# A change to a kernel

A Trainium2 kernel in raw Bass. Each change is traced through the code before it is run; then its result is given, and at the end why.

## The inputs

From the reference program:

~~~python
kernel_name = 'mk_adaln_d1_jaxref_r8_9651f8'
~~~

The reference program's inputs, by name, type and shape:

~~~text
L0_attn_x: float32 [16, 256, 128]
L0_attn_Wq: float32 [128, 128]
L0_attn_bq: float32 [128]
L0_attn_Wk: float32 [128, 128]
L0_attn_bk: float32 [128]
L0_attn_Wv: float32 [128, 128]
L0_attn_bv: float32 [128]
L0_attn_Wo: float32 [128, 128]
L0_attn_bo: float32 [128]
L0_attn_W1: float32 [128, 512]
L0_attn_b1: float32 [512]
L0_attn_W2: float32 [512, 128]
L0_attn_b2: float32 [128]
L0_attn_g1: float32 [128]
L0_attn_beta1: float32 [128]
L0_attn_g2: float32 [128]
L0_attn_beta2: float32 [128]
L0_ffn_W_r: float32 [128, 128]
L0_ffn_W_k: float32 [128, 128]
L0_ffn_W_v: float32 [128, 128]
L0_ffn_mu_r: float32 [128]
L0_ffn_mu_k: float32 [128]
L0_c: float32 [16, 128]
L0_wmod: float32 [128, 768]
~~~

## The kernel

This version passes the check below. Parts that the changes do not touch are left out, as marked.

~~~python
from contextlib import ExitStack
import numpy as np
import concourse.bass as bass
from concourse import mybir
F32 = mybir.dt.float32
ALU = mybir.AluOpType
ACT = mybir.ActivationFunctionType
S, L, D = 16, 256, 128
NC = L // 128
H, DH = 16, 8
FF = 4
EPS_ATTN = 1e-6
EPS_LN = 1e-5
WARM = 6
G1, BETA1, MU, B1, BQ, B2, G2, BETA2, BO, COLS = (S + i for i in (0, 1, 2, 4, 8, 9, 10, 11, 12, 15))
CA, CB, SAMCA, SB, MOVE, KEEP, FIRST, SHIFT, ROW, KINDS = 0, 1, 2, 3, 4, 6, 8, 10, 11, 12
G_ROW, GB_ROW, GATE_ROW = range(3)
R_W, K_W = range(2)
DIRECT = 2
BV_PARTS = ((2, 8), (8, 16))
GM_PARTS = ((0, 2), (2, 6), (6, 11), (11, 16))
X_PARTS = ((0, 1), (1, 2), (2, 4), (4, 8), (8, 16))
LAST = S - 1
def build(nc, a, out, scratch):
    with ExitStack() as ctx:
        def sb(name, shape, dt=F32):
            return ctx.enter_context(nc.sbuf_tensor(name, shape, dt))
        def sem(name):
            return ctx.enter_context(nc.semaphore(name))
        banks = [ctx.enter_context(nc.psum_tensor(f"bank{i}", [128, 512], F32)) for i in range(8)]
# ... lines 31 to 54 left out
        raw_mod = sb("raw_mod", [128, 4 * S])
        warm = sb("warm", [128, 128])
        mod_rows = sb("mod_rows", [S, 3, D])
        bv_rows = sb("bv_rows", [S, D])
# ... lines 59 to 103 left out
        NORMS = ("n1", "ny", "z", "n3", "end")
# ... lines 105 to 121 left out
        cols_mm, bv_mm, bias_mm, b1_mm = map(sem, ("cols_mm", "bv_mm", "bias_mm", "b1_mm"))
        bq_mm, bq_ok, b1_ok = map(sem, ("bq_mm", "bq_ok", "b1_ok"))
        bias_rows_ok, kb_ok = sem("bias_rows_ok"), sem("kb_ok")
        cols_ok, bv_ok = sem("cols_ok"), sem("bv_ok")
# ... lines 126 to 149 left out
        def chunked(bank):
            return bank[:, 0:NC * D].rearrange("p (c d) -> p c d", c=NC)
        def steps(step):
            for t in range(S + 1):
                step(t)
        def live(s):
            return 0 <= s < S
        def draining(t):
            return t >= S
        def part_of(parts, s):
            return next(i for i, (first, end) in enumerate(parts) if first <= s < end)
        def gate_tile(s):
            return wv_gate[s % 4]
        def attention_bank(s):
            return banks[1] if s == LAST else banks[3]
        def hidden_bank(t):
            return banks[3] if draining(t) else banks[2] if t in (2, 3) else banks[6]
        def wait_x(eng, s):
            i = part_of(X_PARTS, s)
            if s < 4 or s == X_PARTS[i][0]:
                eng.wait_ge(x_in[i], 16)
        def need(eng, signal, count, most=S):
            count = min(count, most)
            if count > 0:
                eng.wait_ge(signal, count)
# ... lines 175 to 177 left out
            def load_x(i):
                first, end = X_PARTS[i]
                sp.dma_start(x_all[:, NC * first:NC * end, :], x_dram[:, NC * first:NC * end, :]).then_inc(x_in[i], 16)
# ... lines 181 to 189 left out
            def load_bv(i):
                first, end = BV_PARTS[i]
                sp.dma_start(bv_row[:, first:end, :],
                             scratch["bv"][first:end, :].unsqueeze(0).broadcast_to([128, end - first, D])).then_inc(bv_in[i], 16)
            def load_gm(i):
                first, end = GM_PARTS[i]
                sp.dma_start(gm_rows[:, first:end, :, :],
                             scratch["rows"][first:end, :, :].unsqueeze(0).broadcast_to([128, end - first, 3, D])).then_inc(
                                 gm_in[i], 16)
# ... lines 199 to 221 left out
        def _(act):
# ... lines 223 to 230 left out
            def n1_part(s, c):
                return nc.scalar.activation(n1[s % 2][:, c, :], x_all[:, NC * s + c, :], ACT.Identity,
                                            scale=rstd_n1[s % 2][:, c:c + 1], bias=shift_n1[s % 2][:, c:c + 1])
# ... lines 234 to 248 left out
            def raw_columns(i):
                act.wait_ge(cols_mm, 2 + i)
                k = 2 - 2 * i
                nc.scalar.activation(raw_mod[:, :].rearrange("p (k s) -> p k s", k=4)[:, k:k + 2, :],
                                     banks[1][:, :].rearrange("p (k r) -> p k r", k=4)[:, k:k + 2, 0:S],
                                     ACT.Copy).then_inc(raw_ok, 1)
            def mod_col(kind, s):
                return modT[:, kind, s:s + 1]
            def attention_turned(s):
                need(act, attT_mm, s + 1)
                nc.scalar.activation(attT[:, :], banks[0][:, 0:L], ACT.Copy).then_inc(attT_ok, 1)
            def keep_first(s):
                nc.scalar.activation(keepT[:, :, 0:1], modT[:, FIRST:FIRST + 2, s:s + 1], ACT.Copy)
            def keep(i, s):
                nc.scalar.activation(keepT[:, i, 1:L], banks[2][:, 0:L - 1], ACT.Identity, scale=mod_col(KEEP + i, s),
                                     bias=mod_col(SB, s)).then_inc((keep_ok, keepk_ok)[i], 1)
            def h_turned(s):
                need(act, y_mm, s - 1)
                need(act, hT_mm, s + 1)
                nc.scalar.activation(hT[s % 2][:, :], banks[0][:, 0:L], ACT.Identity, scale=mod_col(CA, s),
                                     bias=mod_col(SHIFT, s)).then_inc(hT_ok, 1)
            def x1_turned(s):
                need(act, x1T_mm, s + 1)
                nc.scalar.activation(x1T[:, :], banks[7][:, 0:L], ACT.Identity, scale=cols[:, G1:G1 + 1],
                                     bias=beta1_b2[:, :]).then_inc(x1T_ok, 1)
            def k_exponent(s):
                if s == 0:
                    act.wait_ge(k_mm, 1)
                need(act, kb_ok, s)
                source = kb[:, :, :] if s else chunked(banks[4])
                nc.scalar.activation(exp_k[:, :, :], source, ACT.Exp, bias=neg1[:, :]).then_inc(expk_ok, 1)
            def q_exponent(s):
                need(act, q_ok, s)
                need(act, q_mm, s + 1)
                nc.scalar.activation(exp_q[:, :], banks[5][:, 0:L], ACT.Exp, bias=bq_col[:, :])
            def q_relu():
                nc.scalar.activation(relu_q[:, :], banks[5][:, 0:L], ACT.Relu, bias=bq_col[:, :]).then_inc(expq_ok, 1)
            def hidden_out(s, f):
                if f % 2 == 0:
                    need(act, (w1a_mm, w1b_mm)[f // 2], s + 1)
                bank = hidden_bank(s + 2) if f >= 2 else banks[7]
                last = nc.scalar.activation(hid[:, f, :], bank[:, f % 2 * L:(f % 2 + 1) * L], ACT.Relu, bias=b1_cols[:, f:f + 1])
                if f % 2:
                    last.then_inc((hida_ok, hidb_ok)[f // 2], 1)
            def state_out(s):
                need(act, aks_mm, s + 1)
                nc.scalar.activation(a_sb[:, :], banks[3][:, 0:D], ACT.Copy).then_inc(a_ok, 1)
            def weights_of(s):
                act.wait_ge(wvo_loaded, 16)
                need(act, wvp_ok, s - 1 - DIRECT)
                nc.scalar.activation(wv_mod[s % 2][:, :], wv, ACT.Copy, scale=mod_col(CA, s)).then_inc(wvm_ok, 1)
            def first_steps():
                act.wait_ge(hT_mm, 1)
                nc.scalar.activation(hT[0][:, :], banks[0][:, 0:L], ACT.Identity, scale=mod_col(CA, 0),
                                     bias=shift_first[:, :]).then_inc(hT_ok, 1)
                n1_part(0, 1).then_inc(n1_ok, 1)
                k_exponent(0)
                act.wait_ge(bq_ok, 1)
                q_exponent(0)
                q_relu()
                state_out(0)
                act.wait_ge(cols_ok, 5)
                h_turned(1)
                raw_columns(0)
                k_exponent(1)
                q_exponent(1)
                raw_columns(1)
                attention_turned(0)
                state_out(1)
                q_relu()
                weights_of(2)
                h_turned(2)
                act.wait_ge(gates_turned, 1)
                nc.scalar.activation(mod_rows[:, :, :], banks[2][0:S, D:4 * D].rearrange("p (k d) -> p k d", k=3),
                                     ACT.Copy).then_inc(rows_ok, 1)
                q_exponent(2)
                q_relu()
                attention_turned(1)
                x1_turned(0)
                k_exponent(2)
                act.wait_ge(b1_ok, 1)
                for f in range(FF):
                    hidden_out(0, f)
                state_out(2)
                take_n1(3)
                weights_of(3)
            def step(t):
                sa, sb_, sd, sc = t, t - 1, t - 2, t - 4
                if t < 3:
                    if t == 0:
                        first_steps()
                    return
                if live(t):
                    h_turned(sa)
                x1_turned(sd)
                if live(t - 4):
                    need(act, mix_ok, sc)
                    need(act, h2T_mm, sc + 1)
                    if sc == 0:
                        act.wait_ge(shift_cols, 2)
                    keep_first(sc)
                    keep(R_W, sc)
                    keep(K_W, sc)
                if live(t):
                    k_exponent(sa)
                    q_exponent(sa)
                    q_relu()
                if draining(t):
                    hidden_out(sd, 0)
                    attention_turned(sb_)
                else:
                    attention_turned(sb_)
                    hidden_out(sd, 0)
                for f in range(1, FF):
                    hidden_out(sd, f)
                if live(t):
                    state_out(sa)
# ... lines 366 to 387 left out
            def squared_relu(bank, relu, square, part, relu_signal, signal, count):
                nc.scalar.activation(relu[:, part], bank[:, part], ACT.Relu).then_inc(relu_signal, 1)
                act.wait_ge(relu_signal, count)
                nc.scalar.activation(square[:, part], relu[:, part], ACT.Square).then_inc(signal, 1)
# ... lines 392 to 396 left out
            def hidden_of_last(f):
                act.wait_ge((w1a_mm, w1b_mm)[f // 2], S + f % 2)
                nc.scalar.activation(hid[:, f, :], banks[(7, 3, 0, 4)[f]][:, 0:L], ACT.Relu,
                                     bias=b1_cols[:, f:f + 1]).then_inc(hid_last, 1)
            def h2_of(s, tile, signal):
                act.wait_ge(h2T_mm, s + 1)
                nc.scalar.activation(tile[:, 1:1 + L], banks[2][:, 0:L], ACT.Identity, scale=mod_col(CB, s),
                                     bias=mod_col(SB, s)).then_inc(signal, 1)
            for f in range(FF):
                hidden_of_last(f)
            act.wait_ge(mixw_ok, 5)
            h2_of(s13, h2[2], h2_13_ok)
            act.wait_ge(shift_ok, LAST - 1)
            for c in range(NC):
                last = nc.scalar.activation(n3[:, c, :], x2[s14 % 3][:, c, :], ACT.Identity, scale=rstd["n3"][:, c:c + 1],
                                            bias=shift_n3[:, c:c + 1])
            last.then_inc(n3_ok, 1)
            act.wait_ge(kk_mm, s13 + 1)
            squared_relu(banks[0], relu_k, ksqT, whole, reluk_ok, ksq_ok, s13 + 1)
            h2_of(s14, h2[0], h2_ok[0])
            act.wait_ge(r_mm, s13 + 1)
            act.wait_ge(prod_ok, s13)
            nc.scalar.activation(tanh_r[:, :, :], chunked(banks[4]), ACT.Tanh, scale=0.5).then_inc(tanh_ok, 1)
            def h2_of_last(c):
                act.wait_ge(h2T_last[c], 1)
                nc.scalar.activation(h2[1][:, 1 + c * 128:1 + (c + 1) * 128], banks[(7, 3)[c]][:, 0:128], ACT.Identity,
                                     scale=mod_col(CB, LAST), bias=mod_col(SB, LAST)).then_inc(h2_ok[1], 1)
            def squared_relu_of_last(c):
                act.wait_ge(kk_last[c], 1)
                squared_relu(banks[(0, 2)[c]], relu_last, ksq_last, (c0, c1)[c], relu_last_ok[c], ksq_last_ok[c], 1)
            def tanh_of_last(c):
                act.wait_ge(r_last[c], 1)
                nc.scalar.activation(tanh_last[:, c, :], banks[(4, 1)[c]][:, c * D:(c + 1) * D], ACT.Tanh,
                                     scale=0.5).then_inc(tanh_last_ok[c], 1)
            h2_of_last(0)
            act.wait_ge(kk_mm, s14 + 1)
            act.wait_ge(v_mm, s13 + 1)
            squared_relu(banks[0], relu_k, ksqT, whole, reluk_ok, ksq_ok, s14 + 1)
            act.wait_ge(r_mm, s14 + 1)
            act.wait_ge(prod_ok, s14)
            nc.scalar.activation(tanh_r[:, :, :], chunked(banks[4]), ACT.Tanh, scale=0.5).then_inc(tanh_ok, 1)
            h2_of_last(1)
            squared_relu_of_last(0)
            tanh_of_last(0)
            squared_relu_of_last(1)
            tanh_of_last(1)
            act.wait_ge(out_last_ok[1], 1)
            act.dma_start(out_dram[LAST, :, 1, :], out_last[:, 1, :]).then_inc(stored_last[1], 16)
        @block.gpsimd
        def _(pool):
            nc.gpsimd.memset(one_pair[:, :], 1.0).then_inc(const_pool, 1)
            nc.gpsimd.memset(ident[:, :], 0.0).then_inc(const_pool, 1)
            headmask = mask[:, 0:D].rearrange("p (h d) -> p h d", h=H)
            nc.gpsimd.memset(mask[:, 0:D], 1.0).then_inc(const_pool, 1)
            pool.wait_ge(const_pool, 3)
            nc.gpsimd.affine_select(out=ident[:, :], in_=ident[:, :], compare_op=ALU.not_equal, fill=1.0, base=0,
                                    pattern=[[-1, 128]], channel_multiplier=1).then_inc(const_pool, 1)
            nc.gpsimd.affine_select(out=headmask, in_=headmask, compare_op=ALU.is_ge, fill=0.0,
                                    base=0, pattern=[[-DH, H], [0, DH]], channel_multiplier=1).then_inc(const_pool, 1)
            pool.wait_ge(const_pool, 5)
            nc.gpsimd.affine_select(out=headmask, in_=headmask, compare_op=ALU.is_ge, fill=0.0,
                                    base=DH - 1, pattern=[[DH, H], [0, DH]], channel_multiplier=-1).then_inc(const_pool, 1)
            for p in range(2):
                nc.gpsimd.memset(wv_plus[p][:, D:D + H], 1.0 / 128).then_inc(const_pool, 1)
            pool.wait_ge(const_pool, 6)
            nc.gpsimd.tensor_copy(mask[:, D:D + H], headmask[:, :, 0]).then_inc(const_pool, 1)
            pool.wait_ge(const_dve, 4)
            def norm_scale(name, count):
                need(pool, mv_ok[name], count)
                nc.gpsimd.tensor_tensor(vare[name][:, :], mv[name][:, :, 1], eps[:, :], ALU.add).then_inc(vare_ok[name], 1)
                need(pool, vare_ok[name], count)
                dest = rstd_n1[(count - 1) % 2] if name == "n1" else rstd[name]
                if name == "n1":
                    need(pool, n1_ok, count - 2)
                if name == "n3":
                    need(pool, n3_ok, count - 1)
                nc.gpsimd.tensor_tensor(dest[:, :], vare[name][:, :], power[:, :], ALU.pow).then_inc(rstd_ok[name], 1)
            def first_scale(s):
                norm_scale("n1", s + 1)
                need(pool, rstd_ok["n1"], s + 1)
                nc.gpsimd.tensor_tensor(mean_r[:, :], mv["n1"][:, :, 0], rstd_n1[s % 2][:, :], ALU.mult).then_inc(mean_ok, 1)
                need(pool, mean_ok, s + 1)
                nc.gpsimd.tensor_tensor(shift_n1[s % 2][:, :], one_pair[:, :], mean_r[:, :], ALU.subtract).then_inc(shift_n1_ok, 1)
            def plus_row(s):
# ... lines 481 to 485 left out
                nc.gpsimd.tensor_tensor(wv_plus[s % 2][:, 0:D], wv_mod[s % 2][:, :], bv_row[:, s, :], ALU.add).then_inc(wvp_ok, 1)
            first_scale(0)
            def gate_parts():
                raw = raw_mod[:, 2 * S:4 * S].rearrange("p (k s) -> p k s", k=2)
                pool.wait_ge(raw_ok, 1)
                nc.gpsimd.tensor_scalar(gate_sign[:, :, :], raw, 0.0, 0.5, ALU.is_ge, ALU.subtract).then_inc(gate_ok, 1)
                pool.wait_ge(gate_ok, 1)
                nc.gpsimd.tensor_tensor(gate_size[:, :, :], gate_sign[:, :, :], raw, ALU.mult).then_inc(gate_ok, 1)
                pool.wait_ge(gate_ok, 2)
                nc.gpsimd.tensor_scalar(gate_pos[:, :, :], gate_size[:, :, :], 0.125, 4.0, ALU.max, ALU.mult).then_inc(gate_ok, 1)
            def gate_columns():
                pool.wait_ge(gate_ok, 3)
                nc.gpsimd.tensor_tensor(gates[:, :, :], gate_sign[:, :, :], gate_pos[:, :, :], ALU.mult).then_inc(gate_ok, 1)
                pool.wait_ge(gate_ok, 4)
                pool.wait_ge(cols_loaded, 16)
                nc.gpsimd.tensor_tensor(gate_cols[:, G_ROW:GB_ROW + 1, :], gates[:, 0:1, :].broadcast_to([128, 2, S]),
                                        cols[:, G2:G2 + 2].unsqueeze(2).broadcast_to([128, 2, S]), ALU.mult)
                nc.gpsimd.tensor_scalar(gate_cols[:, GATE_ROW, :], gates[:, 1, :], 0.5, None, ALU.mult).then_inc(gate_ok, 1)
            def gate_weights(s):
                need(pool, v_mm, s - 3)
                pool.wait_ge(gm_in[part_of(GM_PARTS, s)], 16)
                nc.gpsimd.tensor_tensor(gate_tile(s)[:, :], wvT, gm_rows[:, s, GATE_ROW, :], ALU.mult).then_inc(wvg_ok, 1)
            def x_plus_shift(s, tile):
                pool.wait_ge(gm_in[part_of(GM_PARTS, s)], 16)
                nc.gpsimd.tensor_tensor(tile[:, :, :], x_all[:, NC * s:NC * (s + 1), :],
                                        gm_rows[:, s, GB_ROW:GB_ROW + 1, :].broadcast_to([128, NC, D]),
                                        ALU.add).then_inc(xb_ok, 1)
            def take_out(s):
                need(pool, stored[s % 2], 16 * (s // 2), 16 * S)
                need(pool, prod_ok, s + 1)
                nc.gpsimd.tensor_tensor(out_sb[s % 2][:, :, :], x2[s % 3][:, :, :], prod[:, :, :], ALU.add).then_inc(out_ok, 1)
            def mixing_weights():
                pool.wait_ge(mix_loaded, 16)
                pool.wait_ge(cols_loaded, 16)
                nc.gpsimd.tensor_tensor(mix_now[:, :, :], mix_w[:, 0:2, :],
                                        cols[:, MU:MU + 2].unsqueeze(2).broadcast_to([128, 2, D]), ALU.mult).then_inc(mixw_ok, 1)
                pool.wait_ge(mixw_ok, 1)
                nc.gpsimd.tensor_tensor(mix_prev[:, :, :], mix_w[:, 0:2, :], mix_now[:, :, :],
                                        ALU.subtract).then_inc(mixw_ok, 1)
                for i in range(3):
                    nc.gpsimd.memset(h2[i][:, 0:1], 0.0).then_inc(mixw_ok, 1)
            def first_steps():
                first_scale(1)
                gate_parts()
                first_scale(2)
                gate_columns()
                norm_scale("ny", 1)
                mixing_weights()
                plus_row(2)
                first_scale(3)
                norm_scale("ny", 2)
                plus_row(3)
                x_plus_shift(0, xb)
                norm_scale("z", 1)
            def step(t):
                sa, sb_, sd, sp_, sc = t, t - 1, t - 2, t - 3, t - 4
                if t < 3:
                    if t == 0:
                        first_steps()
                    return
                if t == 3:
                    first_scale(4)
                if live(t - 4) and t < S:
                    if sc == 0:
                        pool.wait_ge(mix_loaded, 16)
                    gate_weights(sc)
                y_first = t == S
                if y_first:
                    gate_weights(LAST)
                    need(pool, x2_ok, sd)
                    x_plus_shift(sd, xb)
                    norm_scale("ny", sb_ + 1)
                if live(t - 3):
                    norm_scale("n3", sp_ + 1)
                if live(t - 1) and not y_first:
                    norm_scale("ny", sb_ + 1)
                if live(t + 2):
                    first_scale(sa + 2)
                if DIRECT <= t + 1 < S:
                    plus_row(t + 1)
                if live(t - 2) and t < S:
# ... lines 567 to 579 left out
            def tail_scale(name, part, count):
                pool.wait_ge(vare_last, count)
                nc.gpsimd.tensor_tensor(rstd[name][:, part], vare[name][:, part], power[:, part],
                                        ALU.pow).then_inc(rstd_ok[name], 1)
# ... lines 584 to 594 left out
        def _(dve):
            nc.vector.memset(warm[:, :], 1.0).then_inc(warm_ok, 1)
            nc.vector.memset(neg1[:, :], -1.0).then_inc(const_dve, 1)
            nc.vector.memset(bk_pad[:, :], 0.0).then_inc(pad_ok, 1)
# ... lines 599 to 603 left out
            def norm_stats(name, source):
                for c in range(NC):
                    ins = nc.vector.bn_stats(stats[name][:, c, :], source(c))
                ins.then_inc(stats_ok[name], 1)
            def norm_mv(name, count=None):
                if count is not None:
                    dve.wait_ge(const_dve, 1)
                    need(dve, stats_ok[name], count)
                for c in range(NC):
                    ins = nc.vector.bn_aggr(mv[name][:, c, :], stats[name][:, c, :])
                ins.then_inc(mv_ok[name], 1)
# ... lines 615 to 621 left out
            def x_chunk(t):
                return lambda c: x_all[:, NC * t + c, :]
# ... lines 624 to 631 left out
            dve.wait_ge(bq_mm, 1)
            nc.vector.tensor_tensor(bq_col[:, :], cols[:, BQ:BQ + 1], banks[7][:, 0:1], ALU.subtract).then_inc(bq_ok, 1)
            def n1_chunk(s, c):
                dve.wait_ge(shift_n1_ok, s + 1)
                return nc.vector.tensor_scalar(n1[s % 2][:, c, :], x_all[:, NC * s + c, :], rstd_n1[s % 2][:, c:c + 1],
                                               shift_n1[s % 2][:, c:c + 1], ALU.mult, ALU.add)
# ... lines 638 to 647 left out
            def direct_weights(s):
                dve.wait_ge(direct_mm, s + 1)
                dve.wait_ge(wvo_loaded, 16)
                nc.vector.scalar_tensor_tensor(wv_plus[s][:, 0:D], wv, modT[:, CA, s:s + 1], banks[2][:, s * D:(s + 1) * D],
                                               ALU.mult, ALU.add).then_inc(direct_ok, 1)
            def second_columns():
                dve.wait_ge(raw_ok, 2)
                nc.vector.tensor_scalar(modT[:, CB, :], raw_mod[:, 0:S], 1.0, None, ALU.add)
                nc.vector.tensor_copy(modT[:, SB, :], raw_mod[:, S:2 * S]).then_inc(cols_ok, 1)
# ... lines 657 to 666 left out
            def take_n3(t):
                sp_ = t - 3
                need(dve, h2T_mm, sp_)
                normalise("n3", n3, lambda c: x2[(t - 3) % 3][:, c, :], sp_ + 1, n3_ok)
            def shift_of_n3(s):
                need(dve, rstd_ok["n3"], s + 1)
                need(dve, n3_ok, min(s, LAST - 2))
                nc.vector.scalar_tensor_tensor(shift_n3[:, :], mv["n3"][:, :, 0], -1.0, rstd["n3"][:, :], ALU.mult,
                                               ALU.mult).then_inc(shift_ok, 1)
# ... lines 676 to 707 left out
            def mix_half(i, s):
                need(dve, (keep_ok, keepk_ok)[i], s + 1)
                nc.vector.scalar_tensor_tensor(mixT[:, i, :], banks[2][:, 0:L], modT[:, MOVE + i, s:s + 1],
                                               keepT[:, i, :], ALU.mult, ALU.add).then_inc((mix_ok, mixk_ok)[i], 1)
            y = chunked(banks[1])
            def u_of(s):
                return attention_bank(s)[:, 0:NC * (D + H)].rearrange("p (c e) -> p c e", c=NC)
            def q_elu(s):
                need(dve, expq_ok, s + 1)
                nc.vector.scalar_tensor_tensor(qT[:, :], exp_q[:, :], 1.0, relu_q[:, :], ALU.min, ALU.add).then_inc(q_ok, 1)
            def k_elu(s):
                need(dve, expk_ok, s + 1)
                plain = kb[:, :, :] if s else chunked(banks[4])
                nc.vector.scalar_tensor_tensor(k_sb[:, :, :], exp_k[:, :, :], 1.0, plain, ALU.min, ALU.max).then_inc(k_ok, 1)
            def k_biased(s):
                need(dve, k_mm, s + 1)
                need(dve, bias_rows_ok, 1)
                nc.vector.tensor_tensor(kb[:, :, :], chunked(banks[4]), bias_rows[:, :].unsqueeze(1).broadcast_to([128, NC, D]),
                                        ALU.add).then_inc(kb_ok, 1)
            def denominators(s):
                need(dve, u_mm, s + 1)
                nc.vector.tensor_scalar(den[:, :, :], u_of(s)[:, :, D:D + H], EPS_ATTN, None, ALU.add).then_inc(den_ok, 1)
            def reciprocals(s):
                need(dve, den_ok, s + 1)
                nc.vector.reciprocal(rden[:, :, :], den[:, :, :]).then_inc(rden_ok, 1)
            def attention(s):
                need(dve, rden_ok, s + 1)
                for c in range(NC):
                    last = nc.vector.tensor_tensor(att[:, c, :].rearrange("p (h d) -> p h d", h=H),
                                                   u_of(s)[:, c, 0:D].rearrange("p (h d) -> p h d", h=H),
                                                   rden[:, c, :].unsqueeze(2).broadcast_to([128, H, DH]), ALU.mult)
                last.then_inc(att_ok, 1)
            def masked_state(s):
                need(dve, kv_mm, s + 1)
                need(dve, u_mm, s)
                nc.vector.tensor_tensor(kvs[:, :], banks[3][:, 0:D + H], mask[:, :], ALU.mult).then_inc(kvs_ok, 1)
            def x_stats(s):
                wait_x(dve, s)
                norm_stats("n1", x_chunk(s))
            def x_mv(s):
                need(dve, mean_ok, s)
                norm_mv("n1", s + 1)
            def y_stats(s):
                need(dve, y_mm, s + 1)
                norm_stats("ny", lambda c: y[:, c, :])
            def y_norm(s):
                normalise("ny", ny, lambda c: y[:, c, :], s + 1, ny_ok)
            def first_steps():
                x_stats(1)
                x_mv(1)
                dve.wait_ge(bv_loaded, 16)
                dve.wait_ge(bv_mm, 1)
                nc.vector.scalar_tensor_tensor(bv_rows[:, :], bv_bias[:, :], 1.0 / 128, banks[6][0:S, 2 * D:3 * D], ALU.mult,
                                               ALU.add).then_inc(bv_ok, 1)
                k_elu(0)
                direct_weights(0)
                dve.wait_ge(hT_mm, 1)
                n1_chunk(1, 0)
                n1_chunk(1, 1).then_inc(n1_ok, 1)
                q_elu(0)
                dve.wait_ge(const_pool, 9)
                masked_state(0)
                x_stats(2)
                denominators(0)
                reciprocals(0)
                k_biased(1)
                attention(0)
                x_mv(2)
                k_elu(1)
                direct_weights(1)
                need(dve, aks_mm, 1)
                n1_chunk(2, 0)
                n1_chunk(2, 1).then_inc(n1_ok, 1)
                q_elu(1)
                masked_state(1)
                y_stats(0)
                norm_mv("ny", 1)
                denominators(1)
                reciprocals(1)
                attention(1)
                y_norm(0)
                k_biased(2)
                dve.wait_ge(b1_mm, 1)
                nc.vector.tensor_tensor(b1_cols[:, :], cols[:, B1:B1 + FF], banks[6][:, 0:FF], ALU.subtract).then_inc(b1_ok, 1)
                x_stats(3)
                x_mv(3)
                k_elu(2)
                q_elu(2)
                y_stats(1)
                norm_mv("ny", 2)
                second_columns()
                shift_columns()
                y_norm(1)
                masked_state(2)
                x_stats(4)
                x_mv(4)
            def step(t):
                sa, sb_, sd, sp_, sc = t, t - 1, t - 2, t - 3, t - 4
                x2_p = x2[(t - 3) % 3]
                if t < 3:
                    if t == 0:
                        first_steps()
                    return
                step_end(t - 1)
                if live(t):
                    centred(sp_)
                    denominators(sb_)
                    reciprocals(sb_)
                    k_biased(sa)
                    attention(sb_)
                    if live(t - 4):
                        mix_half(K_W, sc)
                    k_elu(sa)
                    middle(sp_)
                    need(dve, x2_ok, sp_ + 1)
                    norm_stats("n3", lambda c: x2_p[:, c, :])
                    if live(t - 4):
                        mix_half(R_W, sc)
                    norm_mv("n3", sp_ + 1)
                    y_stats(sb_)
                    q_elu(sa)
                    norm_mv("ny", sb_ + 1)
                    if live(t + 2):
                        x_stats(t + 2)
                        x_mv(t + 2)
                    masked_state(sa)
                    shift_of_n3(sp_)
                    y_norm(sb_)
                    return
                denominators(sb_)
                reciprocals(sb_)
                attention(sb_)
                mix_half(K_W, sc)
                mix_half(R_W, sc)
                centred(sp_)
                middle(sp_)
                y_stats(sb_)
                norm_mv("ny", sb_ + 1)
                need(dve, x2_ok, sp_ + 1)
                norm_stats("n3", lambda c: x2_p[:, c, :])
                norm_mv("n3", sp_ + 1)
                y_norm(sb_)
                gated(sc)
                take_n3(t)
            steps(step)
            s13, s14 = LAST - 2, LAST - 1
            def stats_of(name, source, c):
                nc.vector.bn_stats(stats[name][:, c, :], source).then_inc(stats_ok[name], 1)
            def mv_of(name, c, count):
                dve.wait_ge(stats_ok[name], count)
                nc.vector.bn_aggr(mv[name][:, c, :], stats[name][:, c, :]).then_inc(mv_ok[name], 1)
            def vare_of(name, part, count):
                dve.wait_ge(mv_ok[name], count)
                nc.vector.tensor_scalar(vare[name][:, part], mv[name][:, part, 1], EPS_LN, None, ALU.add).then_inc(vare_last, 1)
            def z_of_last(c):
                return banks[(6, 1)[c]][:, c * D:(c + 1) * D]
            def z_norm_of_last(c):
                dve.wait_ge(z_last[c], 1)
                stats_of("z", z_of_last(c), c)
                mv_of("z", c, S + c)
                vare_of("z", slice(c, c + 1), S + c)
            def centred_last(c):
                nc.vector.scalar_tensor_tensor(z1[:, c, :], z_of_last(c), mv["z"][:, c, 0:1], gm_rows[:, LAST, G_ROW, :],
                                               ALU.subtract, ALU.mult).then_inc(z1_ok, 1)
# ... lines 872 to 877 left out
            def n3_norm_of_last(c):
                dve.wait_ge(x2_last[c], 1)
                stats_of("end", x2_end[:, c, :], c)
                mv_of("end", c, 1 + c)
                vare_of("end", slice(c, c + 1), 1 + c)
            def n3_of_last(c):
                dve.wait_ge(rstd_ok["end"], 1 + c)
                nc.vector.tensor_scalar(n3_end[:, c, :], x2_end[:, c, :], mv["end"][:, c, 0:1], rstd["end"][:, c:c + 1],
                                        ALU.subtract, ALU.mult).then_inc(n3_last[c], 1)
# ... lines 887 to 892 left out
            def out_of_last(c):
                dve.wait_ge(prod_last_ok[c], 1)
                nc.vector.tensor_tensor(out_last[:, c, :], x2_end[:, c, :], prod_last[:, c, :],
                                        ALU.add).then_inc(out_last_ok[c], 1)
            z = chunked(banks[6])
            dve.wait_ge(z_mm, LAST)
            norm_stats("z", lambda c: z[:, c, :])
            norm_mv("z", LAST)
            vare_of("z", slice(0, NC), LAST)
            centred(s14)
            middle(s14)
            dve.wait_ge(x2_ok, LAST)
            norm_stats("n3", lambda c: x2[s14 % 3][:, c, :])
            norm_mv("n3", LAST)
            vare_of("n3", slice(0, NC), LAST)
            z_norm_of_last(0)
            centred_last(0)
            shift_of_n3(s14)
            z_norm_of_last(1)
            middle_last(0)
            n3_norm_of_last(0)
            centred_last(1)
            middle_last(1)
            n3_of_last(0)
            n3_norm_of_last(1)
            gated(s13)
            n3_of_last(1)
            gated(s14)
            gated_last(0)
            out_of_last(0)
            gated_last(1)
            out_of_last(1)
        @block.tensor
        def _(pe):
            pe.wait_ge(warm_ok, 1)
            def keep_warm(count):
                for _ in range(count):
                    nc.tensor.matmul(banks[7][:, 0:128], warm[:, :], warm[:, :], start=True, stop=True)
            keep_warm(WARM)
            def modulation_columns(bank, chunks, first=0):
                for i, chunk in enumerate(chunks, first):
                    last = nc.tensor.matmul(bank[:, i * 128:(i + 1) * 128], wmod[:, chunk * D:(chunk + 1) * D],
                                            siluT[:, :].unsqueeze(1).broadcast_to([128, 128 // S, S]), start=True, stop=True)
                return last
            pe.wait_ge(kq_loaded, 16)
            pe.wait_ge(cols_loaded, 16)
            nc.tensor.matmul(banks[7][:, 0:D], wq, cols[:, BO:BO + 1].broadcast_to([128, 128]), start=True,
                             stop=True).then_inc(bq_mm, 1)
            nc.tensor.matmul(banks[6][:, D:2 * D], cols[:, BO:BO + 1].broadcast_to([128, 128]), wk, start=True, stop=False)
            pe.wait_ge(const_dve, 5)
            pe.wait_ge(bias_loaded, 16)
            nc.tensor.matmul(banks[6][:, D:2 * D], neg_row[:, :], bk_pad[:, :], start=False, stop=True).then_inc(bias_mm, 1)
            pe.wait_ge(silu_ok, 2)
            pe.wait_ge(wmod_loaded[0], 16)
            modulation_columns(banks[1], (1, 0)).then_inc(cols_mm, 1)
            def second_modulation(chunks, first):
                pe.wait_ge(wmod_loaded[1], 16)
                pe.wait_ge(cols_ok, 4)
                modulation_columns(banks[1], chunks, first).then_inc(cols_mm, 1)
            def turn_gates():
                pe.wait_ge(gate_ok, 5)
                pe.wait_ge(direct_ok, DIRECT)
                for i in range(3):
                    last = nc.tensor.transpose(banks[2][0:S, (1 + i) * D:(2 + i) * D], gate_cols[:, i, :], ident[:, :])
                last.then_inc(gates_turned, 1)
            def hidden_bias(f0, f1):
                for f in range(f0, f1):
                    last = nc.tensor.matmul(banks[6][:, f:f + 1], w1[:, f * 128:(f + 1) * 128], cols[:, B2:B2 + 1],
                                            start=True, stop=True)
                if f1 == FF:
                    last.then_inc(b1_mm, 1)
            def bv_product():
                pe.wait_ge(cols_ok, 4)
                pe.wait_ge(wvo_loaded, 16)
                nc.tensor.matmul(banks[6][0:S, 2 * D:3 * D], modT[:, ROW, :], wv, start=True, stop=True).then_inc(bv_mm, 1)
            def direct_row(s):
                pe.wait_ge(bv_ok, 1)
                nc.tensor.matmul(banks[2][:, s * D:(s + 1) * D], ident[0:S, s:s + 1].broadcast_to([S, 128]), bv_rows[:, :],
                                 start=True, stop=True).then_inc(direct_mm, 1)
            def transpose_in(bank, tile, signal):
                for c in range(NC):
                    last = nc.tensor.transpose(bank[:, c * 128:(c + 1) * 128], tile[:, c, :], ident[:, :])
                last.then_inc(signal, 1)
            def residual_into(bank, tileT, c):
                return nc.tensor.matmul(bank[:, c * D:(c + 1) * D], tileT[:, c * 128:(c + 1) * 128], ident[:, :],
                                        start=(c == 0), stop=False, is_transpose=True)
            def feed_forward_out(f0, f1):
                for f in range(f0, f1):
# ... lines 981 to 1004 left out
            def attention_product(s):
                if live(s):
# ... lines 1007 to 1010 left out
                    for c in range(NC):
                        last = nc.tensor.matmul(attention_bank(s)[:, c * (D + H):(c + 1) * (D + H)],
                                                qT[:, c * 128:(c + 1) * 128], kvs[:, :], start=True, stop=True)
                    last.then_inc(u_mm, 1)
            def mix_products(t):
                sc = t - 4
                if live(t - 4):
# ... lines 1018 to 1020 left out
                    need(pe, mixk_ok, sc + 1)
                    nc.tensor.matmul(banks[0][:, 0:L], wkT, mixT[:, 1, :], start=True, stop=True).then_inc(kk_mm, 1)
                    need(pe, mix_ok, sc + 1)
                    need(pe, kb_ok, sc + 4, LAST)
                    for c in range(NC):
                        last = nc.tensor.matmul(banks[4][:, c * D:(c + 1) * D], mixT[:, 0, c * 128:(c + 1) * 128], wrT,
                                                start=True, stop=True)
                    last.then_inc(r_mm, 1)
            def k_product(s):
                if s == 0:
                    pe.wait_ge(bias_rows_ok, 1)
                    nc.tensor.matmul(chunked(banks[4]), ident[:, :], bias_rows[:, :].unsqueeze(1).broadcast_to([128, NC, D]),
                                     start=True, stop=False)
                    bv_product()
                elif s == 1:
                    pe.wait_ge(k_ok, 1)
                need(pe, hT_ok, s + 1)
                need(pe, kb_ok, s - 1)
                need(pe, tanh_ok, s - 4)
                for c in range(NC):
                    last = nc.tensor.matmul(banks[4][:, c * D:(c + 1) * D], hT[s % 2][:, c * 128:(c + 1) * 128],
                                            wk, start=(s > 0 and c == 0), stop=(c == NC - 1))
                last.then_inc(k_mm, 1)
            def q_product(s):
                need(pe, q_ok, s)
                need(pe, prod_ok, s - 4)
                nc.tensor.matmul(banks[5][:, 0:L], wq, hT[s % 2][:, :], start=True, stop=True).then_inc(q_mm, 1)
            def state_product(s):
                need(pe, k_ok, s + 1)
                need(pe, kvs_ok, s)
                need(pe, att_ok, s)
                for c in range(NC):
                    last = nc.tensor.matmul(banks[3][:, 0:D], n1[s % 2][:, c, :], k_sb[:, c, :], start=(c == 0),
                                            stop=(c == NC - 1))
                last.then_inc(aks_mm, 1)
            def value_of_state(s):
                need(pe, a_ok, s + 1)
                if s < DIRECT:
                    pe.wait_ge(direct_ok, s + 1)
                else:
                    need(pe, wvp_ok, s - 1)
                nc.tensor.matmul(banks[3][:, 0:D + H], a_sb[:, :], wv_plus[s % 2][:, :], start=True, stop=True).then_inc(kv_mm, 1)
            def n1_transposes(s):
                need(pe, n1_ok, s + 1)
                need(pe, attT_ok, s - 1)
                need(pe, reluk_ok, s - 4)
                transpose_in(banks[0], n1[s % 2], hT_mm)
            def ny_transposes(s):
                need(pe, ny_ok, s + 1)
                need(pe, hida_ok, s)
                transpose_in(banks[7], ny, x1T_mm)
            def hidden_product(s, f):
                bank = hidden_bank(s + 2) if f >= 2 else banks[7]
                return nc.tensor.matmul(bank[:, f % 2 * L:(f % 2 + 1) * L], w1[:, f * 128:(f + 1) * 128], x1T[:, :],
                                        start=True, stop=True)
            def first_steps():
                pe.wait_ge(const_pool, 4)
                pe.wait_ge(n1_turn, 1)
                transpose_in(banks[0], n1[1], hT_mm)
                k_product(0)
                q_product(0)
                direct_row(0)
                state_product(0)
                pe.wait_ge(direct_ok, 1)
                direct_row(1)
                value_of_state(0)
                n1_transposes(1)
                second_modulation((2, 5), 2)
                attention_product(0)
                k_product(1)
                q_product(1)
                pe.wait_ge(raw_ok, 1)
                second_modulation((4, 3), 0)
                attention_transposes(0)
                state_product(1)
                output_product(0)
                value_of_state(1)
                n1_transposes(2)
                turn_gates()
                attention_product(1)
                k_product(2)
                q_product(2)
                pe.wait_ge(w12_loaded, 16)
                pe.wait_ge(bv_ok, 1)
                hidden_bias(0, 2)
                attention_transposes(1)
                hidden_bias(2, FF)
                ny_transposes(0)
                output_product(1)
                need(pe, x1T_ok, 1)
                hidden_product(0, 0)
                hidden_product(0, 1).then_inc(w1a_mm, 1)
                pe.wait_ge(rows_ok, 1)
                hidden_product(0, 2)
                hidden_product(0, 3).then_inc(w1b_mm, 1)
                state_product(2)
                pe.wait_ge(b1_ok, 1)
                for c in range(NC):
                    residual_into(banks[6], x1T, c)
                need(pe, hida_ok, 1)
                feed_forward_out(0, 2)
                value_of_state(2)
                need(pe, hidb_ok, 1)
                feed_forward_out(2, 3)
                n1_transposes(3)
                feed_forward_out(3, FF).then_inc(z_mm, 1)
# ... lines 1127 to 1188 left out
            def value_of_mix(s):
# ... lines 1190 to 1193 left out
                for c in range(NC):
                    last = nc.tensor.matmul(banks[5][:, c * D:(c + 1) * D], ksqT[:, c * 128:(c + 1) * 128], gate_tile(s)[:, :],
                                            start=True, stop=True)
                last.then_inc(v_mm, 1)
            steps(step)
            s13, s14 = LAST - 2, LAST - 1
            def tokens(c):
                return slice(c * 128, (c + 1) * 128)
            def hidden_of_last(f):
                return nc.tensor.matmul(banks[(7, 3, 0, 4)[f]][:, 0:L], w1[:, f * 128:(f + 1) * 128], x1T[:, :],
                                        start=True, stop=True)
            pe.wait_ge(x1T_ok, S)
            hidden_of_last(0).then_inc(w1a_mm, 1)
# ... lines 1207 to 1214 left out
            for c in range(NC):
                dest = banks[(6, 1)[c]][:, c * D:(c + 1) * D]
                nc.tensor.matmul(dest, x1T[:, tokens(c)], ident[:, :], start=True, stop=False, is_transpose=True)
                for f in range(FF):
                    if c == 0:
# ... lines 1220 to 1222 left out
            def value_product(s):
                pe.wait_ge(ksq_ok, s + 1)
                pe.wait_ge(wvg_ok, s + 1)
                pe.wait_ge(prod_ok, s)
                for c in range(NC):
                    last = nc.tensor.matmul(banks[5][:, c * D:(c + 1) * D], ksqT[:, tokens(c)], gate_tile(s)[:, :],
                                            start=True, stop=True)
                last.then_inc(v_mm, 1)
            def key_product(bank, tile, first, count):
                nc.tensor.matmul(bank[:, first:first + count], mix_now[:, K_W, :], tile[:, 1 + first:1 + first + count],
                                 start=True, stop=False)
                return nc.tensor.matmul(bank[:, first:first + count], mix_prev[:, K_W, :], tile[:, first:first + count],
                                        start=False, stop=True)
            def receptance_product(bank, tile, c):
                nc.tensor.matmul(bank[:, c * D:(c + 1) * D], tile[:, 1 + c * 128:1 + (c + 1) * 128], mix_now[:, R_W, :],
                                 start=True, stop=False)
                return nc.tensor.matmul(bank[:, c * D:(c + 1) * D], tile[:, tokens(c)], mix_prev[:, R_W, :], start=False,
                                        stop=True)
            def transpose_last(c):
                pe.wait_ge(n3_last[c], 1)
                pe.wait_ge(hid_last, FF)
                nc.tensor.transpose(banks[(7, 3)[c]][:, 0:128], n3_end[:, c, :], ident[:, :]).then_inc(h2T_last[c], 1)
            def key_last(c):
                pe.wait_ge(h2_ok[1], c + 1)
                if c == 0:
                    pe.wait_ge(reluk_ok, LAST)
                else:
                    pe.wait_ge(h2_ok[0], 1)
                key_product(banks[(0, 2)[c]], h2[1], c * 128, 128).then_inc(kk_last[c], 1)
            def receptance_last(c):
                if c == 0:
                    pe.wait_ge(tanh_ok, LAST)
                else:
                    pe.wait_ge(z1_ok, S + 1)
                receptance_product(banks[(4, 1)[c]], h2[1], c).then_inc(r_last[c], 1)
            def value_last(c):
                pe.wait_ge(ksq_last_ok[c], 1)
                pe.wait_ge(wvg_ok, S)
                if c == 0:
                    pe.wait_ge(prod_ok, LAST)
                nc.tensor.matmul(banks[(5, 6)[c]][:, c * D:(c + 1) * D], ksq_last[:, tokens(c)], gate_tile(LAST)[:, :],
                                 start=True, stop=True).then_inc(v_last[c], 1)
            pe.wait_ge(h2_13_ok, 1)
            pe.wait_ge(mixw_ok, 5)
            pe.wait_ge(reluk_ok, s13)
            key_product(banks[0], h2[2], 0, L).then_inc(kk_mm, 1)
            pe.wait_ge(tanh_ok, s13)
            for c in range(NC):
                last = receptance_product(banks[4], h2[2], c)
            last.then_inc(r_mm, 1)
            pe.wait_ge(n3_ok, LAST)
            transpose_in(banks[2], n3, h2T_mm)
            value_product(s13)
            pe.wait_ge(h2_ok[0], 1)
            pe.wait_ge(reluk_ok, s13 + 1)
            key_product(banks[0], h2[0], 0, L).then_inc(kk_mm, 1)
            transpose_last(0)
            pe.wait_ge(tanh_ok, s13 + 1)
            for c in range(NC):
                last = receptance_product(banks[4], h2[0], c)
            last.then_inc(r_mm, 1)
            transpose_last(1)
            key_last(0)
            value_product(s14)
            receptance_last(0)
            key_last(1)
            value_last(0)
            receptance_last(1)
            value_last(1)
def kernel(**inputs):
    import concourse.bacc as bacc
    from concourse.bass_utils import run_bass_kernel_spmd
    nc = bacc.Bacc("TRN2", target_bir_lowering=False, num_devices=1)
    attn = {n: inputs[f"L0_attn_{n}"] for n in ("x", "Wq", "bq", "Wk", "bk", "Wv", "bv", "Wo", "bo", "W1", "b1", "W2", "b2",
                                               "g1", "beta1", "g2", "beta2")}
    ffn = {n: inputs[f"L0_ffn_{n}"] for n in ("W_r", "W_k", "W_v", "mu_r", "mu_k")}
    laid_out = {
        "x": attn["x"],
        "wmod": inputs["L0_wmod"],
        "cols": np.concatenate([np.asarray(inputs["L0_c"]).T]
                               + [np.reshape(v, (-1, 128)).T for v in (
                                   attn["g1"], attn["beta1"], ffn["mu_r"], ffn["mu_k"], attn["b1"], attn["bq"],
                                   attn["b2"], attn["g2"], attn["beta2"], attn["bo"], attn["bo"], attn["bo"])], axis=1),
        "kqvo": np.stack([attn[n] for n in ("Wk", "Wq", "Wv", "Wo")], axis=1),
        "w12": np.stack([attn["W1"], np.reshape(attn["W2"], (FF, 128, D)).transpose(1, 0, 2).reshape(128, FF * D)], axis=1),
        "mix_w": np.stack([np.asarray(ffn[n]).T for n in ("W_r", "W_k", "W_v")], axis=1),
        "bk": attn["bk"],
        "bv": attn["bv"],
    }
    arrays, aps = {}, {}
    for name, arr in laid_out.items():
        arr = np.ascontiguousarray(arr)
        arrays[f"in_{name}"] = arr
        aps[name] = nc.dram_tensor(f"in_{name}", arr.shape, mybir.dt.from_np(arr.dtype), kind="ExternalInput").ap()
    out = nc.dram_tensor("out", (S, L, D), F32, kind="ExternalOutput").ap()
    scratch = {"bv": nc.dram_tensor("bv_rows_dram", (S, D), F32, kind="Internal").ap(),
               "rows": nc.dram_tensor("mod_rows_dram", (S, 3, D), F32, kind="Internal").ap()}
    build(nc, aps, out, scratch)
    r = run_bass_kernel_spmd(nc, [arrays], core_ids=[0])
    return r.results[0]["out"]
~~~

## The check

Each version is built for the chip and then run in the instruction-level simulator with its race detector on. The run must end, and the outputs must be finite and agree with the reference within bounds. A version can fail by a data race, a semaphore race, a deadlock, NaN or inf, wrong values, a read of memory that it has not written, or a refusal by the build. The simulator fills memory that was never written with NaN and refuses most reads of bytes that still belong to an earlier tile. The race detector takes semaphore waits and drains, with what follows from them, as order. Queue order serves between TensorE's matmuls and transposes, except in the row-tile case below; on another engine it does not order a compute instruction's write after an earlier compute instruction's read, whatever the distance. It also counts as data races, when nothing orders them, two engines on one PSUM bank and 32-partition quadrant, reads included; two matmuls from different row tiles of one tiling mode into one bank and quadrant; and two Pool instructions in which different Q7 cores both read or both write the same 16 partitions, the cores being counted from each operand's start partition. A wait on an engine's compute instruction covers its earlier compute instructions. Most reads of SBUF or PSUM bytes last written under another tensor's name are refused, padding included.

## Change 1, to the kernel above

~~~diff
--- before.py
+++ after.py
@@ -314,18 +314,18 @@
                 q_exponent(1)
                 raw_columns(1)
                 attention_turned(0)
+                q_relu()
                 state_out(1)
-                q_relu()
                 weights_of(2)
                 h_turned(2)
                 act.wait_ge(gates_turned, 1)
                 nc.scalar.activation(mod_rows[:, :, :], banks[2][0:S, D:4 * D].rearrange("p (k d) -> p k d", k=3),
                                      ACT.Copy).then_inc(rows_ok, 1)
                 q_exponent(2)
-                q_relu()
                 attention_turned(1)
                 x1_turned(0)
                 k_exponent(2)
+                q_relu()
                 act.wait_ge(b1_ok, 1)
                 for f in range(FF):
                     hidden_out(0, f)
@@ -432,13 +432,13 @@
             act.wait_ge(kk_mm, s14 + 1)
             act.wait_ge(v_mm, s13 + 1)
             squared_relu(banks[0], relu_k, ksqT, whole, reluk_ok, ksq_ok, s14 + 1)
+            h2_of_last(1)
             act.wait_ge(r_mm, s14 + 1)
             act.wait_ge(prod_ok, s14)
             nc.scalar.activation(tanh_r[:, :, :], chunked(banks[4]), ACT.Tanh, scale=0.5).then_inc(tanh_ok, 1)
-            h2_of_last(1)
             squared_relu_of_last(0)
+            squared_relu_of_last(1)
             tanh_of_last(0)
-            squared_relu_of_last(1)
             tanh_of_last(1)
             act.wait_ge(out_last_ok[1], 1)
             act.dma_start(out_dram[LAST, :, 1, :], out_last[:, 1, :]).then_inc(stored_last[1], 16)
@@ -526,8 +526,8 @@
                     nc.gpsimd.memset(h2[i][:, 0:1], 0.0).then_inc(mixw_ok, 1)
             def first_steps():
                 first_scale(1)
+                first_scale(2)
                 gate_parts()
-                first_scale(2)
                 gate_columns()
                 norm_scale("ny", 1)
                 mixing_weights()
@@ -765,14 +765,14 @@
                 n1_chunk(1, 0)
                 n1_chunk(1, 1).then_inc(n1_ok, 1)
                 q_elu(0)
+                x_stats(2)
                 dve.wait_ge(const_pool, 9)
                 masked_state(0)
-                x_stats(2)
+                x_mv(2)
                 denominators(0)
                 reciprocals(0)
                 k_biased(1)
                 attention(0)
-                x_mv(2)
                 k_elu(1)
                 direct_weights(1)
                 need(dve, aks_mm, 1)
@@ -827,11 +827,14 @@
                     y_stats(sb_)
                     q_elu(sa)
                     norm_mv("ny", sb_ + 1)
+                    if t == 3:
+                        shift_of_n3(sp_)
                     if live(t + 2):
                         x_stats(t + 2)
                         x_mv(t + 2)
                     masked_state(sa)
-                    shift_of_n3(sp_)
+                    if t > 3:
+                        shift_of_n3(sp_)
                     y_norm(sb_)
                     return
                 denominators(sb_)
@@ -1074,12 +1077,15 @@
                 return nc.tensor.matmul(bank[:, f % 2 * L:(f % 2 + 1) * L], w1[:, f * 128:(f + 1) * 128], x1T[:, :],
                                         start=True, stop=True)
             def first_steps():
+                pe.wait_ge(bq_ok, 1)
+                keep_warm(1)
                 pe.wait_ge(const_pool, 4)
                 pe.wait_ge(n1_turn, 1)
                 transpose_in(banks[0], n1[1], hT_mm)
                 k_product(0)
                 q_product(0)
                 direct_row(0)
+                keep_warm(1)
                 state_product(0)
                 pe.wait_ge(direct_ok, 1)
                 direct_row(1)
@@ -1284,8 +1290,8 @@
             transpose_last(1)
             key_last(0)
             value_product(s14)
+            key_last(1)
             receptance_last(0)
-            key_last(1)
             value_last(0)
             receptance_last(1)
             value_last(1)
~~~

### Trace

1. The hunks in order.
- ACT `first_steps`: `q_relu()` for 1 moves before `state_out(1)`, and for 2 after `k_exponent(2)` (bank 5, `relu_q`, `expq_ok`).
- ACT tail: `h2_of_last(1)` moves before the `tanh_r` activation for s14, and `squared_relu_of_last(1)` before `tanh_of_last(0)` (banks 3, 2, 4).
- Pool: `first_scale(2)` moves before `gate_parts()`.
- DVE start: `x_stats(2)` moves before the `const_pool` wait, and `x_mv(2)` directly after `masked_state(0)`.
- DVE step 3: `shift_of_n3(0)` moves before `x_stats(5)`.
- PE start: a `bq_ok` wait and two `keep_warm(1)` into bank 7.
- PE tail: `key_last(1)` moves before `receptance_last(0)`.

2. Relu for 1. Is `relu_q` free? `q_exponent(1)` already waited for `q_ok` 1 and `q_mm` 2. `q_elu(1)` may now run sooner and write `qT`, which `attention_product(0)` reads. `expq_ok` 2 follows `q_mm` 2, and `q_product(1)` is behind `attention_product(0)` on PE, so that read is covered.

3. Relu for 2. It now stands behind `attT_mm` 2, `x1T_mm` 1 and `kb_ok` 2. Could one of these need `q_elu(2)`? On DVE, `y_norm(0)`, `attention(1)` and `k_biased(2)` all precede `k_elu(2)` and `q_elu(2)`. On PE the transposes follow `q_product(2)`, which needs only `q_ok` 2. `relu_q` is protected by that same `q_ok` 2. There is no cycle.

4. ACT tail, s13=13, s14=14. `h2_of_last(1)` waits for `h2T_last[1]`. PE reaches `transpose_last(1)` after `tanh_ok` 14, which the preceding tanh supplies, and after `n3_last[1]`. DVE places `n3_of_last(1)` between `gated(s13)` and `gated(s14)`, so it cannot need `tanh_ok` 15. The Pool tail is left out, but its `rstd_ok["end"]` 2 had to arrive before `gated(s14)` in this DVE order already. The write touches h2[1] columns 129..256, while `key_last(0)` and `receptance_last(0)` read 0..128, so the ranges are disjoint.

5. PE tail. `key_last(1)` loses the `tanh_ok` 15 wait ahead of it. Does bank 2 need it? The last reader there is `h2_of(s14, h2[0], h2_ok[0])`, and `key_last(1)` waits for `h2_ok[0]` 1. Its operand needs `h2_ok[1]` 2, both increments being ACT's in order. Bank 4 is still guarded by `tanh_ok` 15 in `receptance_last(0)`.

6. Cycle between the two tails: ACT does h2(1), tanh s14, squares 0 and 1, tanh 0, tanh 1. PE does key 0, value s14, key 1, receptance 0. `kk_last[1]` needs h2(1), and `r_last[0]` needs tanh s14; both are earlier on ACT. `value_last(0)` then meets `prod_ok` 15. `tanh_r` keeps its `prod_ok` 14 guard.

7. Pool and DVE start. `x_stats(2)` overwrites `stats["n1"]`, last read by `x_mv(1)`. The wait `shift_n1_ok` 2 in `n1_chunk(1, 0)` stands before it and implies `mv_ok` 2. `x_mv(2)` asks `mean_ok` 2, given by `first_scale(1)`.

8. `first_scale(2)` writes `rstd_n1[0]`, `shift_n1[0]` and `mean_r`. Without the `raw_ok` wait, are their readers finished? `n1_ok` 1 comes from ACT `n1_part(0, 1)`. DVE's increment follows `k_elu(0)`, hence `expk_ok` 1 and that ACT instruction, so the two increments are ordered. `mv_ok` 3 comes behind `n1_chunk(1, 0)` and its `shift_n1_ok` 2, which orders the old `mean_r` read. `x_mv(2)` needs `kv_mm` 1 ahead of it, a chain free of the gate work.

9. Step t=3. `shift_of_n3(0)` needs `rstd_ok["n3"]` 1. Pool runs `first_scale(4)` (fed by `x_mv(4)` and `n1_ok` 3), then `norm_scale("n3", 1)`, and only later `first_scale(5)`, which needs `x_mv(5)`. DVE can therefore advance. At t=4 and t=14 the order is the old one. The moved instruction is `shift_n3`'s first write, so no older reader matters.

10. `keep_warm`. Does it overwrite bank 7 under DVE? `bq_col` reads `banks[7][:, 0:1]` and increments `bq_ok`, which PE now awaits. The second product comes later on PE. `x1_turned(0)` waits for `x1T_mm` 1, and `ny_transposes(0)` rewrites columns 0..255. `warm` was written before `warm_ok`. `bq_ok` follows `bq_mm`, issued before `first_steps`. The DVE lines just ahead of it are left out and partly unknown, but no printed line makes them wait on `first_steps` products.

11. Weighing: every move keeps a semaphore path, and no printed cycle or lost guard remains. The riskiest new access is the first `keep_warm(1)` write of bank 7, closed by `pe.wait_ge(bq_ok, 1)`; next is Pool's earlier overwrite of slot 0, closed by `mv_ok` 3 and `n1_ok` 1. The forecast is a pass.

Verdict before the run: it passes the check (chance of passing: 88 in 100).

### Result

The version passed the check. It also gave the right result on a Trainium2 chip.

## Why change 1 passed

A near version failed with a data race:

~~~text
PsumBankConflict: PSUM bank conflict (core 0): DVE READ(bank7) and the earlier PE WRITE(bank7) both use PSUM bank 7, partitions 0-31, and nothing orders them: the earlier instruction is PE instruction #12 and engine DVE is only synchronized with PE instructions through #7.
Prior Instruction I-2578 :  PE Matmult out=[dt.float32@bank7_set+128:[[512, 128], [1, 128]]] in=[dt.float32@warm_set:[[128, 128], [1, 128]], dt.float32@warm_set:[[128, 128], [1, 128]]] start_tensor_calc=True stop_tensor_calc=True tile_size=(128, 128) tile_position=(0, 0) 
[cut]
~~~

From that version to this one:

~~~diff
--- before.py
+++ after.py
@@ -931,5 +931,5 @@
             def keep_warm(count):
                 for _ in range(count):
-                    nc.tensor.matmul(banks[7][:, 128:256], warm[:, :], warm[:, :], start=True, stop=True)
+                    nc.tensor.matmul(banks[7][:, 0:128], warm[:, :], warm[:, :], start=True, stop=True)
             keep_warm(WARM)
             def modulation_columns(bank, chunks, first=0):
@@ -1078,4 +1078,5 @@
                                         start=True, stop=True)
             def first_steps():
+                pe.wait_ge(bq_ok, 1)
                 keep_warm(1)
                 pe.wait_ge(const_pool, 4)
~~~

The easiest break is the new `keep_warm(1)` at the head of PE `first_steps`. It writes `banks[7][:, 0:128]` while DVE may still read `banks[7][:, 0:1]` for `bq_col`. PE's `bq_mm` product precedes that read, but nothing from DVE back to PE followed it ahead of the new write. The added `pe.wait_ge(bq_ok, 1)` supplies that: `bq_ok` is the increment on the `bq_col` instruction itself, so the write starts only after the read.

The near version shows what the line prevents. It lacked the wait and wrote columns 128 to 255 (`bank7_set+128`). The message reports "DVE READ(bank7)" against the "earlier PE WRITE(bank7)", partitions 0-31, DVE being synchronized with PE only through #7 while the write is #12. Disjoint columns did not help. The rule, in the message and in the Trainium skill's PSUM page, goes by bank and 32-partition quadrant, reads included. The message does not print the DVE instruction; it is likely the `bq_col` read, whose wait is `dve.wait_ge(bq_mm, 1)`.

The later `keep_warm(1)`, after `direct_row(0)`, is behind the same wait, and ACT's first printed read of bank 7, `x1_turned(0)`, waits for `x1T_mm` 1. The return of the columns to `0:128` is safe only because the wait orders the whole instruction.

The trace in hindsight. The forecast was right. Step 10 decided it: it named the bank 7 read and the `bq_ok` wait. Step 7 says `x_mv(2)` "asks `mean_ok` 2, given by `first_scale(1)`", which holds, as `first_scale` increments `mean_ok` once per call. Step 8 says `mv_ok` 3 comes "behind `n1_chunk(1, 0)`"; the new DVE order puts `x_mv(2)` after it, so this holds too. Step 4 leans on the left-out Pool tail, and step 10 on left-out DVE lines before the `bq_mm` wait, for freedom from a cycle. The pass settles both: the run ended. It settles steps 3, 6 and 9 on deadlock likewise.

To carry over. When a warm-up or dummy matmul is added to a PSUM bank that another engine reads, check that each such read is ordered with it: either what PE has waited for ahead of the matmul covers that reader, such as the reader's own increment or that of a later compute instruction of its engine, or what the reader's engine has waited for covers the matmul; choosing other columns of the same bank and quadrant gives no protection.
